# A change to a kernel

A Trainium2 kernel in raw Bass. Each change is traced through the code before it is run; then its result is given, and at the end why.

## The inputs

From the reference program:

~~~python
kernel_name = 'mk_gnn_resnorm_d4_gnn_r32_359e8f'
~~~

The reference program's inputs, by name, type and shape:

~~~text
x: float32 [3125, 256]
src: int32 [50000]
dst: int32 [50000]
edge_attr_10: float32 [50000, 10]
edge_attr_128: float32 [50000, 128]
edge_attr_4: float32 [50000, 4]
edge_attr_64: float32 [50000, 64]
L0_gnn_w_00_0: float32 [64, 64]
L0_gnn_w_11_0: float32 [64, 64]
L0_gnn_w_01_1: float32 [64, 64]
L0_gnn_w_10_1: float32 [64, 64]
L0_gnn_fc_w1: float32 [10, 64]
L0_gnn_fc_w2: float32 [64, 1]
L1_gnn_betas: float32 [4]
L2_gnn_u: float32 [64, 128]
L2_gnn_W1: float32 [448, 512]
L2_gnn_b1: float32 [512]
L2_gnn_W2: float32 [512, 256]
L2_gnn_b2: float32 [256]
L3_gnn_W_edge: float32 [128, 256]
L3_gnn_b_edge: float32 [256]
L3_gnn_W1: float32 [256, 256]
L3_gnn_b1: float32 [256]
L3_gnn_W2: float32 [256, 256]
L3_gnn_b2: float32 [256]
L3_gnn_eps: float32 []
L3_gnn_gamma: float32 [256]
L3_gnn_beta: float32 [256]
~~~

## The kernel

This version passes the check below. Parts that the changes do not touch are left out, as marked.

~~~python
import math
from contextlib import ExitStack
import concourse.bass as bass
from concourse import mybir
F32 = mybir.dt.float32
F16 = mybir.dt.float16
I32 = mybir.dt.int32
ALU = mybir.AluOpType
ACT = mybir.ActivationFunctionType
AX = mybir.AxisListType
P = 128
N = 3125
E = 50000
D = 256
MUL = 64
W = -(-N // P)
NPAD = W * P
# ... lines 18 to 20 left out
RING = 10
# ... lines 22 to 27 left out
PAIR_ITERS = -(-E // (SE * UNROLL))
# ... lines 29 to 45 left out
TROWS = NPAD + P
TABLES = 6
# ... lines 48 to 54 left out
GROUPS = [(g, min(4, W - g)) for g in range(0, W, 4)]
HID = 512
class Tally:
    def __init__(self, sem, base):
        self.sem, self.n = sem, base
    def link(self, eng, ins):
        ins.then_inc(self.sem, 1)
        self.n = self.n + 1
        eng.wait_ge(self.sem, self.n)
def wait_pos(eng, sem, value):
    if not (isinstance(value, int) and value <= 0):
        eng.wait_ge(sem, value)
def window(t, w):
    return t[:, bass.ds(w, 1), :].rearrange("p w d -> p (w d)")
def for_pairs(eng, body, n=W - 1):
# ... lines 70 to 79 left out
class Program:
    def __init__(self, nc, ctx, io):
        self.nc, self.ctx, self.io = nc, ctx, io
        self.sems = []
        self.ps = ctx.enter_context(nc.psum_tensor("ps", [P, 8, 512], F32))
        self.zeroed = nc.alloc_semaphore(name="zeroed")
        self.zero_count = 16 * (W + 1 + -(-TABLES * TROWS * 65 // (P * NPAD)))
        self.kept = nc.alloc_semaphore(name="kept")
# ... lines 88 to 90 left out
        self.X = self.sb(ctx, "X", [P, W, D])
        self.iota = self.sb(ctx, "iota", [P, P])
        self.lower = self.sb(ctx, "lower", [P, P])
        self.ident = self.sb(ctx, "ident", [P, P])
        self.ident16 = self.sb(ctx, "ident16", [P, P], F16)
        self.part = self.sb(ctx, "part", [P, 1])
# ... lines 97 to 103 left out
    def sb(self, ctx, name, shape, dt=F32):
        return ctx.enter_context(self.nc.sbuf_tensor(name, shape, dt))
    def sem(self, name):
        self.sems.append(self.nc.alloc_semaphore(name=name))
        return self.sems[-1]
    def end_stage(self):
        self.nc.clear_and_free_semaphores(self.sems)
        self.sems = []
        self.nc.all_engine_barrier()
    def setup(self):
        nc, io = self.nc, self.io
        dst_in, x_in = self.sem("su_dst_in"), self.sem("su_x_in")
        consts, chain, sums, zero_ready = self.sem("su_consts"), self.sem("su_chain"), self.sem("su_sums"), self.sem("su_zero_ready")
        part_ready, xpad = self.sem("su_part"), self.sem("su_xpad")
        pchain = self.sem("su_pchain")
        with ExitStack() as ctx:
            sb = lambda name, shape, dt=F32: self.sb(ctx, name, shape, dt)
            zeros = self.zeros
            ones = sb("ones", [P, P])
# ... lines 123 to 136 left out
            waits = sb("waits", [P, 2, W])
# ... lines 138 to 146 left out
            def _(sp):
                sp.dma_start(dst_all[:, :], io["dst_t"]).then_inc(dst_in, 16)
                sp.wait_ge(xpad, 1)
                sp.dma_start(self.X[:, 0:W - 1, :],
                             io["x"][0:(W - 1) * P, :].rearrange("(w p) d -> p w d", p=P)).then_inc(x_in, 16)
                sp.dma_start(self.X[0:TAIL, W - 1, :], io["x"][(W - 1) * P:N, :]).then_inc(x_in, 16)
                sp.wait_ge(zero_ready, 1)
                for w in range(ZEROED_FIRST):
                    sp.dma_start(self.count_rows[w], zeros[:]).then_inc(self.zeroed, 16)
                sp.wait_ge(x_in, 32)
# ... lines 157 to 176 left out
            def _(dve):
# ... lines 178 to 203 left out
                for h in range(2):
                    half = kept_of[:, h * PAIR_ITERS // 2:(h + 1) * PAIR_ITERS // 2, :]
# ... lines 206 to 224 left out
                for w in range(1, W + 1):
                    if w > 1:
                        last = nc.vector.tensor_tensor(osum[:], osum[:], late[:, (w - 1) % 2, :], ALU.add)
# ... lines 228 to 237 left out
            def _(pe):
                pe.wait_ge(consts, 1)
                pe.wait_ge(part_ready, 1)
                nc.tensor.matmul(self.ps[:, 0, 0:W + 1], ones[:], below[:], start=True,
                                 stop=True).then_inc(sums, 1)
# ... lines 243 to 257 left out
    def layer0_edges(self, ACC):
        nc, io, ps = self.nc, self.io, self.ps
# ... lines 260 to 262 left out
        hid_ready, silu_ready, rad_ready = self.sem("a_hid"), self.sem("a_silu"), self.sem("a_rad")
        factors, scaled, hot = self.sem("a_factors"), self.sem("a_scaled"), self.sem("a_hot")
        summed, added = self.sem("a_summed"), self.sem("a_added")
# ... lines 266 to 269 left out
        with ExitStack() as ctx:
# ... lines 271 to 273 left out
            rows = sb("rows", [P, RING, 2, D])
            fc1, fc2 = sb("fc1", [20, P]), sb("fc2", [P, 2])
            hid = sb("hid", [P, 2, P])
# ... lines 277 to 304 left out
            def loop(eng, body):
                body(0)
                with eng.Fori(1, PAIR_ITERS - 1) as i:
                    body(i)
                for i in range(PAIR_ITERS - 1, ITERS):
                    body(i)
            @block.sync
            def _(sp):
# ... lines 313 to 320 left out
                def body(i):
                    for b in range(UNROLL):
                        s, k, _ = step(i, b)
                        if isinstance(i, int) and s in zeroing:
                            piece, zero = zeroing[s]
                            sp.dma_start(piece, zero).then_inc(self.zeroed, 16)
                        wait_pos(sp, summed, 2 * (s - RING + 1))
                        o = sp.value_load(self.off[0:1, bass.ds(s, 1)], min_val=0, max_val=EP - SE)
                        sp.dma_start(rec[:, k, :, :], io["rec"][bass.ds(o, SE), :]
                                     .rearrange("(t p) c -> p t c", t=2)).then_inc(ld[k], 16)
                        sp.dma_start(emb[:, k, :], io["emb"][:, bass.ds(o, P)]).then_inc(ld[k], 16)
                sums = io["sums"].rearrange("(p r) c -> p (r c)", p=P)
# ... lines 333 to 371 left out
                def body(i):
                    for b in range(UNROLL):
                        s = i * UNROLL + b
                        if not (isinstance(s, int) and s + LEAD >= STEPS):
                            gather(i, b + LEAD)
                        if b in SOON and not (isinstance(i, int) and i == 0):
                            scatter(i, SOON.index(b))
# ... lines 379 to 419 left out
            def _(pe):
                pe.wait_ge(once, 64)
                def hidden(i, b):
                    s, k, it = step(i, b)
                    pe.wait_ge(ld[k], 32 * (it + 1))
                    wait_pos(pe, silu_ready, s)
                    nc.tensor.matmul(ps[:, 0, 0:P], fc1[:], emb[:, k, :], start=True,
                                     stop=True).then_inc(hid_ready, 1)
# ... lines 428 to 470 left out
            def _(dve):
# ... lines 472 to 516 left out
                def compare(i, b):
# ... lines 518 to 522 left out
                    for q in range(2):
# ... lines 524 to 528 left out
                        last = nc.vector.scalar_tensor_tensor(junk[:, q, :], key_row(b % 2, 0, 2), mine,
# ... lines 530 to 603 left out
    def norm_end(self, ctx, tag, Y):
        nc = self.nc
        st = self.sb(ctx, tag + "_st", [P, W, 6])
        mv = self.sb(ctx, tag + "_mv", [P, W, 2])
        std = self.sb(ctx, tag + "_std", [P, W])
        epsc = self.sb(ctx, tag + "_eps", [P, 1])
        var_ready, std_ready = self.sem(tag + "_var"), self.sem(tag + "_stdr")
        rec_ready, written = self.sem(tag + "_rec"), self.sem(tag + "_norm")
        stats_ready = self.sem(tag + "_stats")
        def scalar_part(act):
            act.wait_ge(var_ready, 1)
            nc.scalar.activation(std[:], mv[:, :, 1], ACT.Sqrt, bias=epsc[:]).then_inc(std_ready, 1)
        def vector_begin(dve):
            nc.vector.memset(epsc[:], 1.0e-5).then_inc(rec_ready, 1)
            dve.wait_ge(rec_ready, 1)
        def vector_part(dve, summed, count):
# ... lines 620 to 633 left out
    def layer0_nodes(self, ACC):
        nc, io, ps = self.nc, self.io, self.ps
        loaded, scaled = self.sem("b_loaded"), self.sem("b_scaled")
        turned, moved, mixed, resid = self.sem("b_turned"), self.sem("b_moved"), self.sem("b_mixed"), self.sem("b_resid")
        staged, vsums = self.sem("b_staged"), self.sem("b_vsums")
        tick = self.sem("b_tick")
        scale = 1.679177 / (math.sqrt(2.0 * MUL) * math.sqrt(64.0) * math.sqrt(16.0))
        with ExitStack() as ctx:
            wgt = self.sb(ctx, "wgt", [P, 2, MUL])
            stage = self.sb(ctx, "stage", [P, 2, 512])
            vsum = self.sb(ctx, "vsum", [P, 2, MUL])
            turn = self.sb(ctx, "turn", [P, 2, 512])
            Y = self.sb(ctx, "Yb", [P, W, D])
            scalar_part, vector_begin, vector_part, _ = self.norm_end(ctx, "bn", Y)
            block = ctx.enter_context(nc.Block())
            @block.sync
            def _(sp):
                sp.dma_start(wgt[0:MUL, 0, :], io["w_00_0"]).then_inc(loaded, 16)
                sp.dma_start(wgt[MUL:P, 0, :], io["w_11_0"]).then_inc(loaded, 16)
                sp.dma_start(wgt[0:MUL, 1, :], io["w_01_1"]).then_inc(loaded, 16)
                sp.dma_start(wgt[MUL:P, 1, :], io["w_10_1"]).then_inc(loaded, 16)
            @block.gpsimd
            def _(pool):
                self.late_pairs(pool, tick, range(0, WITH_NODES))
# ... lines 658 to 678 left out
            def _(act):
                act.wait_ge(loaded, 64)
                nc.scalar.mul(wgt[MUL:P, 0, :], wgt[MUL:P, 0, :], 1.0 / math.sqrt(3.0)).then_inc(scaled, 1)
                def move(w, k):
                    act.wait_ge(turned, w + 1)
                    wait_pos(act, mixed, w - 1)
                    nc.scalar.copy(turn[:, k, :], ps[:, k, :]).then_inc(moved, 1)
                for_pairs(act, move)
                move(W - 1, 0)
                scalar_part(act)
            @block.vector
            def _(dve):
# ... lines 691 to 701 left out
                def residual(w, k):
# ... lines 703 to 706 left out
                    ins = nc.vector.scalar_tensor_tensor(
# ... lines 708 to 715 left out
    def attention(self, layer, T, HS, betas, places, ss):
        nc, ps, H = self.nc, self.ps, self.X
# ... lines 718 to 720 left out
        scaled, turned, t_high, t_low = (self.sem(n + x) for x in ("scaled", "turned", "thigh", "tlow"))
        h_high, h_low = self.sem(n + "hhigh"), self.sem(n + "hlow")
        tick = self.sem(n + "tick0")
        with ExitStack() as ctx:
# ... lines 725 to 748 left out
            def _(pool):
                if layer == 0:
                    self.late_pairs(pool, tick, range(WITH_NODES, WITH_NODES + WITH_NORMS))
                def low(w, k):
                    pool.wait_ge(h_high, w + 1)
                    nc.gpsimd.tensor_tensor(window(HS[1], w), window(H, w), window(HS[0], w),
                                            ALU.subtract).then_inc(h_low, 1)
                for_pairs(pool, low)
                low(W - 1, 0)
            @block.vector
            def _(dve):
# ... lines 760 to 769 left out
                def low(w, k):
                    dve.wait_ge(t_high, w + 1)
                    part = bass.ds(w * P, P)
# ... lines 773 to 779 left out
            def _(pe):
                def turn(w, k):
                    pe.wait_ge(scaled, w + 1)
                    wait_pos(pe, t_low, w - 1)
                    for t in range(2):
                        last = nc.tensor.transpose(ps[:, k, t * P:(t + 1) * P], hn[:, k, t * P:(t + 1) * P],
                                                   self.ident[:])
                    last.then_inc(turned, 1)
                for_pairs(pe, turn)
                turn(W - 1, 0)
# ... lines 790 to 794 left out
        totalled, landed, consts, tick = (self.sem(n + x) for x in ("totalled", "landed", "consts", "tick"))
# ... lines 796 to 798 left out
        mixed, done, chain = (self.sem(n + x) for x in ("mixed", "done", "chain"))
        with ExitStack() as ctx:
# ... lines 801 to 806 left out
            first = self.sb(ctx, n + "first", [P, TABLES, P])
# ... lines 808 to 942 left out
            def _(act):
# ... lines 944 to 955 left out
                def totals(w, k):
# ... lines 957 to 960 left out
                    nc.scalar.copy(total[:, k, :, :], totals_ps(k)).then_inc(totalled, 1)
# ... lines 962 to 979 left out
                act.wait_ge(consts, 1)
# ... lines 981 to 996 left out
            def _(pool):
                nc.gpsimd.memset(floor[:], FLOOR).then_inc(consts, 1)
                nc.gpsimd.memset(attr[:, :, :, MUL:MUL + 1], 1.0).then_inc(consts, 1)
                def scatter(w, k):
# ... lines 1001 to 1004 left out
                    if not (isinstance(w, int) and w == 0):
                        pool.wait_ge(landed, 16 * TABLES * w)
# ... lines 1007 to 1022 left out
                else:
                    for_pairs(pool, scatter)
                    scatter(W - 1, 0)
                    pool.wait_ge(landed, 16 * TABLES * W)
            @block.vector
            def _(dve):
# ... lines 1029 to 1033 left out
                def logit(w, k, ahead=False, before=True):
# ... lines 1035 to 1039 left out
                    for c in range(NSC):
# ... lines 1041 to 1044 left out
                        nc.vector.scalar_tensor_tensor(L[:, k, cols], ps[:, c % 4, 0:SC], betas[:, layer:layer + 1],
                                                       L[:, k, cols], ALU.mult, ALU.add).then_inc(logits, 1)
# ... lines 1047 to 1051 left out
                    nc.vector.tensor_scalar(neg[:, k:k + 1], mx[:, k:k + 1], -1.0, None,
                                            ALU.mult).then_inc(max_ready, 1)
                def match(w, k):
                    dve.wait_ge(attr_in, 32 * (w + 1))
                    wait_pos(dve, merged, w - 1)
                    nc.vector.tensor_tensor(same[:, k, :, :], ids[:, k, :].rearrange("p (q e) -> p q e", q=TABLES),
                                            srcf[:, bass.ds(group(w), TABLES)].unsqueeze(2)
                                            .to_broadcast([P, TABLES, P]), ALU.is_equal).then_inc(matched, 1)
                def firsts(w, k):
                    dve.wait_ge(matched, w + 1)
                    nc.vector.tensor_tensor(first[:], same[:, k, :, :],
                                            self.lower[:].unsqueeze(1).to_broadcast([P, TABLES, P]),
                                            ALU.mult).then_inc(placing, 1)
                    dve.wait_ge(placing, 3 * w + 1)
                    nc.vector.tensor_reduce(earlier[:, k, :], first[:], AX.X, ALU.add).then_inc(placing, 1)
# ... lines 1067 to 1071 left out
                def spots(w, k):
                    dve.wait_ge(placing, 3 * w + 3)
                    nc.vector.tensor_tensor(spot[:, k, :], skip[:, k, :], away[:, bass.ds(group(w), TABLES)],
                                            ALU.mult).then_inc(spotted, 1)
                def places_of(w, k):
                    dve.wait_ge(spotted, w + 1)
                    wait_pos(dve, landed, 16 * TABLES * (w - 1))
                    nc.vector.tensor_tensor(place[:, k, :], spot[:, k, :], home[:, bass.ds(group(w), TABLES)],
                                            ALU.add).then_inc(placed, 1)
                def low(w, k, part):
# ... lines 1082 to 1085 left out
                    ins = nc.vector.tensor_tensor(parts[1][:, k, cols], Ex[:, cols], parts[0][:, k, cols],
# ... lines 1087 to 1089 left out
                def invert(w, k):
# ... lines 1091 to 1093 left out
                    t.link(dve, nc.vector.scalar_tensor_tensor(rden[:, k:k + 1], mx[:, k:k + 1], 0.1 * NO_EDGE,
                                                               rden[:, k:k + 1], ALU.is_gt, ALU.mult))
                def finish(w, k):
                    dve.wait_ge(mixed, w + 1)
                    nc.vector.tensor_scalar(window(H, at(w)), ps[:, 6 + k, 0:D], rden[:, k:k + 1], 0.0, ALU.mult,
# ... lines 1099 to 1117 left out
                if layer == 0:
                    dve.wait_ge(self.kept, 16)
                run(dve, window_part, W - 3)
                window_part(W - 3, 0, ahead=False)
                for part in range(LOWS):
                    low(W - 1, 0, part)
# ... lines 1124 to 1127 left out
    def prepare_attention(self, betas, places):
        nc, io = self.nc, self.io
        srcf, spare, home, away = places
        loaded, scaled, consts, homes = (self.sem("p_" + x) for x in ("in", "scaled", "consts", "homes"))
        with ExitStack() as ctx:
            base = self.sb(ctx, "p_base", [P, TABLES])
            dump = self.sb(ctx, "p_dump", [P, TABLES])
            src_i = self.sb(ctx, "p_src", [P, SUM_TILES], I32)
            block = ctx.enter_context(nc.Block())
            def by_table(t):
                return t[:].rearrange("p (g q) -> p g q", q=TABLES)
            @block.sync
            def _(sp):
                sp.dma_start(betas[:], io["betas"].to_broadcast([P, 4])).then_inc(loaded, 16)
                sp.dma_start(src_i[:], io["src_s"]).then_inc(loaded, 16)
                sp.dma_start(io["x_kept"].rearrange("(w p) d -> p w d", p=P), self.X[:]).then_inc(self.kept, 16)
            @block.gpsimd
            def _(pool):
                nc.gpsimd.iota(base[:], [[TROWS, TABLES]], base=0, channel_multiplier=0,
                               allow_small_or_imprecise_dtypes=True)
                nc.gpsimd.iota(dump[:], [[TROWS, TABLES]], base=NPAD, channel_multiplier=1,
                               allow_small_or_imprecise_dtypes=True).then_inc(consts, 1)
            @block.vector
            def _(dve):
                dve.wait_ge(loaded, 32)
                dve.wait_ge(consts, 1)
                nc.vector.tensor_scalar(betas[:], betas[:], 1.0 / (SN * SN), None, ALU.mult)
                nc.vector.tensor_copy(srcf[:], src_i[:]).then_inc(scaled, 1)
                dve.wait_ge(scaled, 1)
                nc.vector.tensor_scalar(spare[:], srcf[:], float(N), None, ALU.is_ge)
                every = lambda t: t[:].unsqueeze(1).to_broadcast([P, SUM_TILES // TABLES, TABLES])
# ... lines 1159 to 1197 stand in the diff
            W1a = sb("W1a", [MUL, HID])
            W1u = sb("W1u", [P, HID])
            W2 = sb("W2", [P, KH, D])
# ... lines 1201 to 1335 stand in the diff
        xg = [self.sem(f"h_rows_in{k}") for k in range(RING)]
        once, biased, stored, zeroed = (self.sem("h_" + x) for x in ("once", "biased", "stored", "zeroed"))
        edge_ready, pre_ready, msg_ready, hot = (self.sem("h_" + x) for x in ("edge", "pre", "msg", "hot"))
        summed, added, locals_ready, tick = (self.sem("h_" + x) for x in ("summed", "added", "locals", "tick"))
        with ExitStack() as ctx:
            sb = lambda name, shape, dt=F32: self.sb(ctx, name, shape, dt)
            We = sb("We", [P, D])
            be = sb("be", [P, D])
            XB = sb("XB", [P, W, D])
            sd = sb("h_sd", [P, RING, 2, 2], I32)
            attr = sb("h_attr", [P, RING, SE])
            rows = sb("h_rows", [P, RING, 2, D])
            pre = sb("h_pre", [P, 2, 2, D])
            msg = sb("h_msg", [P, 2, 2, D])
            dl = sb("h_dl", [P, 2, 2])
            oh = sb("h_oh", [P, 4, P])
            block = ctx.enter_context(nc.Block())
            def step(i, b):
                return i * UNROLL + b, b % RING, i * TURNS + b // RING
            def loop(eng, body):
                body(0)
                with eng.Fori(1, ITERS - 1) as i:
                    body(i)
                body(ITERS - 1)
            @block.sync
            def _(sp):
                sp.dma_start(We[:], io["W_edge"]).then_inc(once, 16)
                sp.dma_start(be[:], io["b_edge"].to_broadcast([P, D])).then_inc(once, 16)
# ... lines 1364 to 1367 left out
                def body(i):
                    for b in range(UNROLL):
                        s, k, _ = step(i, b)
                        wait_pos(sp, summed, s - RING + 1)
                        o = sp.value_load(self.off[0:1, bass.ds(s, 1)], min_val=0, max_val=EP - SE)
                        sp.dma_start(sd[:, k, :, :], io["sd"][bass.ds(o, SE), :]
                                     .rearrange("(p t) c -> p t c", t=2)).then_inc(ld[k], 16)
                        sp.dma_start(attr[:, k, :], io["attr128"][:, bass.ds(o, SE)]).then_inc(ld[k], 16)
                loop(sp, body)
            @block.gpsimd
            def _(pool):
                pool.wait_ge(stored, 16 * (W // 5))
                pool.sem_inc(tick, 1)
                def body(i):
                    for b in range(UNROLL):
                        _, k, it = step(i, b)
                        pool.wait_ge(ld[k], 32 * (it + 1))
                        pool.sem_inc(tick, 1)
                        for q in range(2):
                            pool.indirect_dma_start(
                                out=rows[:, k, q, :], out_offset=None, in_=io["rows3"],
                                in_offset=bass.IndirectOffsetOnAxis(ap=sd[:, k, q, 0:1], axis=0)).then_inc(xg[k], 16)
                loop(pool, body)
            @block.tensor
            def _(pe):
# ... lines 1393 to 1402 left out
                def body(i):
                    for b in range(UNROLL):
# ... lines 1405 to 1409 left out
                        wait_pos(pe, added, s - 1)
# ... lines 1411 to 1413 left out
                        last.then_inc(summed, 1)
# ... lines 1415 to 1417 left out
            def _(act):
                def body(i):
                    for b in range(UNROLL):
                        s = i * UNROLL + b
                        act.wait_ge(pre_ready, s + 1)
                        wait_pos(act, summed, s - 1)
                        nc.scalar.activation(msg[:, b % 2, :, :], pre[:, b % 2, :, :],
                                             ACT.Relu).then_inc(msg_ready, 1)
                loop(act, body)
            @block.vector
            def _(dve):
# ... lines 1429 to 1433 left out
                def local(i, b):
                    s, k, it = step(i, b)
                    dve.wait_ge(ld[k], 32 * (it + 1))
                    nc.vector.tensor_tensor(dl[:, b % 2, :], sd[:, k, :, 1],
                                            self.win_col[:, bass.ds(s, 1)].to_broadcast([P, 2]),
                                            ALU.subtract).then_inc(locals_ready, 1)
                def add(s, p):
                    w = dve.value_load(self.win[0:1, bass.ds(s, 1)], min_val=0, max_val=W - 1)
                    dve.wait_ge(summed, s + 1)
                    wait_pos(dve, added, s)
                    a = window(AGG, w)
                    nc.vector.tensor_tensor(a, a, ps[:, 2 + p, 0:D], ALU.add).then_inc(added, 1)
# ... lines 1446 to 1466 left out
    def layer3_nodes(self, AGG):
        nc, io, ps = self.nc, self.io, self.ps
        loaded, eps1, h_ready, turned, moved = (self.sem("i_" + x) for x in ("loaded", "eps1", "h", "turned", "moved"))
        z1, r1, z2, r2 = (self.sem("i_" + x) for x in ("z1", "r1", "z2", "r2"))
        chain, bvar, bstd, coef, act_done, back, resid = (self.sem("i_" + x) for x in (
# ... lines 1472 to 1474 left out
        with ExitStack() as ctx:
# ... lines 1476 to 1480 left out
            stage = sb("i_stage", [P, 4 * D])
# ... lines 1482 to 1489 left out
            Y = sb("Yi", [P, W, D])
            scalar_part, vector_begin, vector_part, written = self.norm_end(ctx, "last", Y)
            block = ctx.enter_context(nc.Block())
            def loop(eng, body):
                body(0, 4)
                with eng.Fori(1, W // 4) as i:
                    body(i, 4)
                body(W // 4, W % 4)
            @block.sync
            def _(sp):
                for name, tile in (("V1", V1), ("V2", V2)):
                    sp.dma_start(tile[:], io[name].rearrange("(t p) n -> p t n", p=P)).then_inc(loaded, 16)
                for name, tile in (("c1", c1), ("c2", c2), ("gamma", gamma), ("beta", beta)):
                    sp.dma_start(tile[:], io[name]).then_inc(loaded, 16)
                sp.dma_start(eps[:], io["eps"].to_broadcast([P, 1])).then_inc(loaded, 16)
                for w in range(0, W, 5):
                    sp.wait_ge(written, w + 5)
                    full = min(w + 5, W - 1)
                    sp.dma_start(io["out"][w * P:full * P, :].rearrange("(w p) d -> p w d", p=P),
                                 self.X[:, w:full, :]).then_inc(stored, 16)
                sp.dma_start(io["out"][(W - 1) * P:N, :], self.X[0:TAIL, W - 1, :]).then_inc(stored, 16)
                sp.wait_ge(stored, 16 * (W // 5 + 1))
            @block.vector
            def _(dve):
                vector_begin(dve)
                dve.wait_ge(loaded, 112)
# ... lines 1516 to 1518 left out
                def update(i, m):
                    wait_pos(dve, turned, 2 * i)
                    group = lambda x: x[:, bass.ds(i * 4, m), :].rearrange("p w d -> p (w d)")
                    nc.vector.scalar_tensor_tensor(stage[:, 0:m * D], group(self.X), eps[:], group(AGG),
                                                   ALU.mult, ALU.add).then_inc(h_ready, 1)
# ... lines 1524 to 1537 left out
                nc.vector.tensor_tensor(shf[:], beta[:], shf[:], ALU.subtract).then_inc(coef, 1)
                def residual(w, k):
                    dve.wait_ge(back, w + 1)
                    nc.vector.tensor_tensor(window(Y, w), ps[:, k, 0:D], window(self.X, w), ALU.add).then_inc(resid, 1)
# ... lines 1542 to 1545 left out
            def _(pe):
                pe.wait_ge(loaded, 112)
                def body(i, m):
                    n = m * P
                    pe.wait_ge(h_ready, i + 1)
                    for t in range(2):
# ... lines 1552 to 1554 left out
                        last.then_inc(turned, 1)
                    pe.wait_ge(moved, 2 * i + 2)
# ... lines 1557 to 1570 left out
                loop(pe, body)
                def turn(w, k):
                    pe.wait_ge(act_done, 2 * w + 2)
                    wait_pos(pe, resid, w - 1)
                    for h in range(2):
                        last = nc.tensor.transpose(ps[:, k, h * P:(h + 1) * P], zr[:, k, h, :], self.ident[:])
# ... lines 1577 to 1580 left out
            def _(act):
                act.wait_ge(loaded, 112)
                def body(i, m):
                    n = m * P
                    wait_pos(act, z1, 2 * i)
                    for t in range(2):
                        act.wait_ge(turned, 2 * i + t + 1)
                        nc.scalar.copy(hT[:, t, 0:n], ps[:, t, 0:n]).then_inc(moved, 1)
                    wait_pos(act, z2, 2 * i)
                    for h in range(2):
                        act.wait_ge(z1, 2 * i + h + 1)
                        nc.scalar.activation(gT[:, h, 0:n], ps[:, 2 + h, 0:n], ACT.Relu,
                                             bias=c1[:, h:h + 1]).then_inc(r1, 1)
                    for h in range(2):
                        act.wait_ge(z2, 2 * i + h + 1)
                        nc.scalar.activation(Z[:, h, bass.ds(i * 512, n)], ps[:, 4 + h, 0:n], ACT.Identity,
                                             bias=c2[:, h:h + 1]).then_inc(r2, 1)
                loop(act, body)
                act.wait_ge(bvar, 1)
                act.wait_ge(bn_eps, 1)
                nc.scalar.activation(bsd[:], bmv[:, :, 1], ACT.Sqrt, bias=beps[:]).then_inc(bstd, 1)
                act.wait_ge(coef, 1)
                def relu(w, k):
                    wait_pos(act, back, w - 1)
                    for h in range(2):
                        nc.scalar.activation(zr[:, k, h, :], Z[:, h, bass.ds(w * P, P)], ACT.Relu,
                                             bias=shf[:, h:h + 1], scale=mul[:, h:h + 1]).then_inc(act_done, 1)
                for_pairs(act, relu)
                relu(W - 1, 0)
                scalar_part(act)
def gnn_stack(nc, io):
    with ExitStack() as ctx:
        prog = Program(nc, ctx, io)
        with ExitStack() as inner:
            prog.zeros = prog.sb(inner, "zeros", [P, NPAD])
            prog.setup()
            prog.end_stage()
            ACC = prog.sb(inner, "ACC", [P, W * ACW])
            prog.layer0_edges(ACC)
            prog.end_stage()
            prog.layer0_nodes(ACC)
            prog.end_stage()
        with ExitStack() as inner:
            T = [prog.sb(inner, f"T{x}", [P, 2, NPAD], F16) for x in ("hi", "lo")]
            HS = [prog.sb(inner, f"H{x}", [P, W, D], F16) for x in ("hi", "lo")]
            betas = prog.sb(inner, "betas", [P, 4])
            squares = prog.sb(inner, "squares", [P, W])
            places = [prog.sb(inner, "p_" + x, [P, SUM_TILES]) for x in ("srcf", "spare", "home", "away")]
            prog.prepare_attention(betas, places)
            prog.end_stage()
# ... lines 1631 to 1638 stand in the diff
            AGG = prog.sb(inner, "AGG", [P, W, D])
            prog.layer3_edges(AGG)
            prog.end_stage()
            prog.layer3_nodes(AGG)
def kernel(**inputs):
    import numpy as np
    import concourse.bacc as bacc
    from concourse.bass_utils import run_bass_kernel_spmd
    nc = bacc.Bacc("TRN2", target_bir_lowering=False, num_devices=1)
    a = {name: np.asarray(value) for name, value in inputs.items()}
    src, dst = a["src"], a["dst"]
    spare = SUM_TILES * P - E
    src_in = np.concatenate([src, np.zeros(spare, src.dtype)])
    src_id = np.concatenate([src, np.full(spare, PAD_ID, src.dtype)])
    dst_id = np.concatenate([dst, np.full(spare, PAD_ID, dst.dtype)])
    rows = lambda v: np.concatenate([v, np.zeros((spare, v.shape[1]), v.dtype)])
    emb = rows(a["edge_attr_10"]).T
    arrays = {
        "x": a["x"],
        "x_blocks": np.concatenate([a["x"][:, :MUL]] + [a["x"][:, MUL + m::3] for m in range(3)], axis=1),
        "sd": np.stack([src_in, dst_id], axis=1),
        "rec": np.concatenate([src_in[:, None], dst_id[:, None],
                               rows(a["edge_attr_4"]).view(np.int32)], axis=1)[:EP],
# ... lines 1662 to 1666 left out
        "attr64": rows(a["edge_attr_64"]),
        "attr128": rows(a["edge_attr_128"]).T,
# ... lines 1669 to 1672 left out
        "u": a["L2_gnn_u"], "W1": a["L2_gnn_W1"], "b1": a["L2_gnn_b1"].reshape(4, P).T,
        "W2": a["L2_gnn_W2"], "b2": a["L2_gnn_b2"].reshape(1, D),
# ... lines 1675 to 1681 left out
    io = {name[3:]: nc.dram_tensor(name, v.shape, mybir.dt.from_np(v.dtype), kind="ExternalInput").ap()
          for name, v in arrays.items()}
    io["counts"] = nc.dram_tensor("counts", (CARRIED + NPAD, 1), F32, kind="Internal").ap()
    io["sums"] = nc.dram_tensor("sums", (TABLES * TROWS, 65), F32, kind="Internal").ap()
    io["x_kept"] = nc.dram_tensor("x_kept", (NPAD, D), F32, kind="Internal").ap()
# ... lines 1687 to 1691 left out
~~~

## The check

Each version is built for the chip and then run in the instruction-level simulator with its race detector on. The run must end, and the outputs must be finite and agree with the reference within bounds. A version can fail by a data race, a semaphore race, a deadlock, NaN or inf, wrong values, a read of memory that it has not written, or a refusal by the build. The simulator fills memory that was never written with NaN and refuses most reads of bytes that still belong to an earlier tile. The race detector takes semaphore waits and drains, with what follows from them, as order. Queue order serves between TensorE's matmuls and transposes, except in the row-tile case below; on another engine it does not order a compute instruction's write after an earlier compute instruction's read, whatever the distance. It also counts as data races, when nothing orders them, two engines on one PSUM bank and 32-partition quadrant, reads included; two matmuls from different row tiles of one tiling mode into one bank and quadrant; and two Pool instructions in which different Q7 cores both read or both write the same 16 partitions, the cores being counted from each operand's start partition. A wait on an engine's compute instruction covers its earlier compute instructions. Most reads of SBUF or PSUM bytes last written under another tensor's name are refused, padding included.

## Change 1, to the kernel above

~~~diff
--- before.py
+++ after.py
@@ -1159,39 +1159,20 @@
                 nc.vector.tensor_tensor(by_table(home), by_table(srcf), every(base), ALU.add).then_inc(homes, 1)
                 dve.wait_ge(homes, 1)
                 nc.vector.tensor_tensor(by_table(away), every(dump), by_table(home), ALU.subtract)
-    def add_norm(self):
-        nc = self.nc
-        summed = self.sem("e_summed")
-        loaded = [self.sem(f"e_loaded{k}") for k in range(W // 5)]
-        with ExitStack() as ctx:
-            Y = self.sb(ctx, "e_Y", [P, W, D])
-            scalar_part, vector_begin, vector_part, _ = self.norm_end(ctx, "e", Y)
-            block = ctx.enter_context(nc.Block())
-            @block.sync
-            def _(sp):
-                for k in range(W // 5):
-                    sp.dma_start(Y[:, 5 * k:5 * k + 5, :], self.io["x_kept"][5 * k * P:(5 * k + 5) * P, :]
-                                 .rearrange("(w p) d -> p w d", p=P)).then_inc(loaded[k], 16)
-            @block.scalar
-            def _(act):
-                scalar_part(act)
-            @block.vector
-            def _(dve):
-                vector_begin(dve)
-                for k in range(W // 5):
-                    dve.wait_ge(loaded[k], 16)
-                    five = slice(5 * k, 5 * k + 5)
-                    nc.vector.tensor_tensor(Y[:, five, :], self.X[:, five, :], Y[:, five, :],
-                                            ALU.add).then_inc(summed, 1)
-                vector_part(dve, summed, W // 5)
     def layer2_nodes(self):
         nc, io, ps = self.nc, self.io, self.ps
         C = MUL + 1
         KH = HID // P
-        loaded, u_ready, bias_sum, bias_ready = (self.sem("g_" + x) for x in ("loaded", "u", "bsum", "bias"))
-        tab_in, mean_ready, turned, moved = (self.sem("g_" + x) for x in ("tab", "mean", "turned", "moved"))
-        hid_ready, hid_moved, o_ready, resid, chain, consts, staged = (self.sem("g_" + x) for x in (
-            "hid", "hmoved", "o", "resid", "chain", "consts", "staged"))
+        kept_in = [self.sem(f"g_kept_in{g}") for g in range(len(GROUPS))]
+        tab_in = [self.sem(f"g_tab_in{g}") for g in range(len(GROUPS))]
+        loaded, b2_in, u_ready, bias_sum, bias_ready = (self.sem("g_" + x) for x in ("loaded", "b2", "u", "bsum", "bias"))
+        added, in_stats, in_var, in_std, in_inv, x_ready = (self.sem("g_" + x) for x in (
+            "added", "istats", "ivar", "istd", "iinv", "xready"))
+        mean_ready, turned, moved, hid_ready, hid_moved = (self.sem("g_" + x) for x in (
+            "mean", "turned", "moved", "hid", "hmoved"))
+        with_b2, o_ready, resid, out_stats, out_var, out_std, out_inv = (self.sem("g_" + x) for x in (
+            "withb2", "o", "resid", "ostats", "ovar", "ostd", "oinv"))
+        chain, consts = self.sem("g_chain"), self.sem("g_consts")
         with ExitStack() as ctx:
             sb = lambda name, shape, dt=F32: self.sb(ctx, name, shape, dt)
             W1x = sb("W1x", [P, 2, HID])
@@ -1201,135 +1182,219 @@
             ucol = sb("ucol", [P, 1])
             b1 = sb("b1", [P, KH])
             bias = sb("bias", [P, KH])
-            b2 = sb("b2", [1, D])
-            ones = sb("g_ones", [1, P])
-            tabs = sb("tabs", [P, 4, TABLES, C])
+            b2 = sb("b2", [P, D])
+            epsc = sb("g_eps", [P, 1])
+            tabs = sb("tabs", [P, W, TABLES, C])
             pair = sb("g_pair", [P, 4, 3, C])
             summ = sb("g_sum", [P, 4, C])
             inv = sb("g_inv", [P, 4])
             mean = sb("g_mean", [P, 4, P])
-            stage = sb("g_stage", [P, 4, D])
             xT = sb("xT", [P, 3, 4 * P])
             hid = sb("g_hidT", [P, KH, 4 * P])
             Y = sb("Yg", [P, W, D])
-            scalar_part, vector_begin, vector_part, _ = self.norm_end(ctx, "gn", Y)
+            st, mv, std = sb("g_st", [P, 2, W, 6]), sb("g_mv", [P, 2, W, 2]), sb("g_std", [P, 2, W])
             sums = io["sums"].rearrange("(t r) c -> t r c", t=TABLES)
             block = ctx.enter_context(nc.Block())
-            def loop(eng, body):
-                body(0, 4)
-                with eng.Fori(1, W // 4) as i:
-                    body(i, 4)
-                body(W // 4, W % 4)
+            last_group = len(GROUPS) - 1
             @block.sync
             def _(sp):
-                sp.dma_start(W1x[:], io["W1"][0:D, :].rearrange("(t p) n -> p t n", p=P)).then_inc(loaded, 16)
-                sp.dma_start(W1a[:], io["W1"][D:D + MUL, :]).then_inc(loaded, 16)
+                def kept(g):
+                    w, m = GROUPS[g]
+                    sp.dma_start(Y[:, w:w + m, :], io["x_kept"][w * P:(w + m) * P, :]
+                                 .rearrange("(w p) d -> p w d", p=P)).then_inc(kept_in[g], 16)
+                def tables(g):
+                    w, m = GROUPS[g]
+                    for x in range(w, w + m):
+                        sp.dma_start(tabs[:, x, :, :], sums[:, x * P:(x + 1) * P, :]
+                                     .rearrange("t p c -> p t c")).then_inc(tab_in[g], 16)
+                kept(0)
+                kept(1)
                 sp.dma_start(W1u[:], io["W1"][D + MUL:D + MUL + P, :]).then_inc(loaded, 16)
-                sp.dma_start(W2[:], io["W2"].rearrange("(t p) n -> p t n", p=P)).then_inc(loaded, 16)
                 sp.dma_start(ucol[:], io["u"][0:1, :].rearrange("o p -> p o"),
                              allow_slow_non_contiguous=True).then_inc(loaded, 16)
                 sp.dma_start(b1[:], io["b1"]).then_inc(loaded, 16)
-                sp.dma_start(b2[:], io["b2"]).then_inc(loaded, 16)
-                def body(i, m):
-                    wait_pos(sp, mean_ready, i)
-                    for w in range(m):
-                        sp.dma_start(tabs[:, w, :, :],
-                                     sums[:, bass.ds((i * 4 + w) * P, P), :].rearrange("t p c -> p t c")
-                                     ).then_inc(tab_in, 16)
-                loop(sp, body)
+                tables(0)
+                sp.dma_start(W1x[:], io["W1"][0:D, :].rearrange("(t p) n -> p t n", p=P)).then_inc(loaded, 16)
+                sp.dma_start(W1a[:], io["W1"][D:D + MUL, :]).then_inc(loaded, 16)
+                sp.dma_start(b2[:], io["b2"].to_broadcast([P, D])).then_inc(b2_in, 16)
+                sp.dma_start(W2[:], io["W2"].rearrange("(t p) n -> p t n", p=P)).then_inc(loaded, 16)
+                for g in range(1, len(GROUPS)):
+                    if g > 1:
+                        kept(g)
+                    tables(g)
             @block.gpsimd
             def _(pool):
-                def body(i, m):
-                    wait_pos(pool, turned, 3 * i)
-                    nc.gpsimd.tensor_copy(stage[:, 0:m, :], self.X[:, bass.ds(i * 4, m), :]).then_inc(staged, 1)
-                loop(pool, body)
+                def add_kept(g):
+                    w, m = GROUPS[g]
+                    pool.wait_ge(kept_in[g], 16)
+                    nc.gpsimd.tensor_tensor(self.X[:, w:w + m, :], self.X[:, w:w + m, :], Y[:, w:w + m, :],
+                                            ALU.add).then_inc(added, 1)
+                def add_b2(g):
+                    w, m = GROUPS[g]
+                    pool.wait_ge(x_ready, g + 1)
+                    nc.gpsimd.tensor_tensor(Y[:, w:w + m, :], self.X[:, w:w + m, :],
+                                            b2[:].unsqueeze(1).to_broadcast([P, m, D]),
+                                            ALU.add).then_inc(with_b2, 1)
+                add_kept(0)
+                add_kept(1)
+                pool.wait_ge(b2_in, 16)
+                for g in range(len(GROUPS)):
+                    add_b2(g)
+                    if g + 2 < len(GROUPS):
+                        add_kept(g + 2)
             @block.vector
             def _(dve):
-                vector_begin(dve)
-                nc.vector.memset(mean[:], 0.0)
-                nc.vector.memset(ones[:], 1.0).then_inc(consts, 1)
-                dve.wait_ge(consts, 1)
-                dve.wait_ge(loaded, 112)
-                dve.wait_ge(bias_sum, 1)
-                nc.vector.tensor_tensor(bias[:], ps[:, 7, 0:KH], b1[:], ALU.add).then_inc(bias_ready, 1)
-                def means(t, i, m):
-                    dve.wait_ge(tab_in, 64 * i + 16 * m)
-                    t.link(dve, nc.vector.tensor_tensor(pair[:, 0:m], tabs[:, 0:m, 0:3, :], tabs[:, 0:m, 3:6, :],
-                                                        ALU.add))
+                nc.vector.memset(epsc[:], 1.0e-5).then_inc(consts, 1)
+                nc.vector.memset(mean[:], 0.0).then_inc(consts, 1)
+                dve.wait_ge(consts, 2)
+                t = Tally(chain, 0)
+                def statistics(side, g, source, stats_ready, var_ready):
+                    w, m = GROUPS[g]
+                    for x in range(w, w + m):
+                        last = nc.vector.bn_stats(st[:, side, x, :], source[:, x, :])
+                    last.then_inc(stats_ready, 1)
+                    dve.wait_ge(stats_ready, g + 1)
+                    for x in range(w, w + m):
+                        last = nc.vector.bn_aggr(mv[:, side, x, :], st[:, side, x, :])
+                    last.then_inc(var_ready, 1)
+                def apply(side, g, source, std_ready, inv_ready):
+                    w, m = GROUPS[g]
+                    dve.wait_ge(std_ready, g + 1)
+                    nc.vector.reciprocal(std[:, side, w:w + m], std[:, side, w:w + m]).then_inc(inv_ready, 1)
+                    dve.wait_ge(inv_ready, g + 1)
+                    for x in range(w, w + m):
+                        last = nc.vector.tensor_scalar(self.X[:, x, :], source[:, x, :], mv[:, side, x, 0:1],
+                                                       std[:, side, x:x + 1], ALU.subtract, ALU.mult)
+                    return last
+                def enter(g):
+                    dve.wait_ge(added, g + 1)
+                    statistics(0, g, self.X, in_stats, in_var)
+                def entered(g):
+                    apply(0, g, self.X, in_std, in_inv).then_inc(x_ready, 1)
+                def means(g):
+                    w, m = GROUPS[g]
+                    dve.wait_ge(tab_in[g], 16 * m)
+                    tab = tabs[:, w:w + m]
+                    t.link(dve, nc.vector.tensor_tensor(pair[:, 0:m], tab[:, :, 0:3, :], tab[:, :, 3:6, :], ALU.add))
                     t.link(dve, nc.vector.tensor_tensor(summ[:, 0:m], pair[:, 0:m, 0, :], pair[:, 0:m, 1, :],
                                                         ALU.add))
                     t.link(dve, nc.vector.tensor_tensor(summ[:, 0:m], summ[:, 0:m], pair[:, 0:m, 2, :], ALU.add))
                     t.link(dve, nc.vector.tensor_scalar(inv[:, 0:m], summ[:, 0:m, MUL], 1.0, None, ALU.max))
                     t.link(dve, nc.vector.reciprocal(inv[:, 0:m], inv[:, 0:m]))
-                    wait_pos(dve, moved, 3 * i)
-                    for w in range(m):
-                        last = nc.vector.tensor_scalar(mean[:, w, 0:MUL], summ[:, w, 0:MUL], inv[:, w:w + 1], None,
+                    wait_pos(dve, turned, 3 * g)
+                    for x in range(m):
+                        last = nc.vector.tensor_scalar(mean[:, x, 0:MUL], summ[:, x, 0:MUL], inv[:, x:x + 1], None,
                                                        ALU.mult)
                     last.then_inc(mean_ready, 1)
-                def body(i, m):
-                    t = Tally(chain, i * 5)
-                    means(t, i, m)
-                    for w in range(m):
-                        dve.wait_ge(o_ready, 4 * i + w + 1)
-                        y = window(Y, 4 * i + w)
-                        nc.vector.tensor_tensor(y, ps[:, 5 + w % 2, 0:D], window(self.X, 4 * i + w),
+                def residuals(g):
+                    w, m = GROUPS[g]
+                    dve.wait_ge(with_b2, g + 1)
+                    for x in range(w, w + m):
+                        dve.wait_ge(o_ready, x + 1)
+                        nc.vector.tensor_tensor(Y[:, x, :], ps[:, 5 + x % 2, 0:D], Y[:, x, :],
                                                 ALU.add).then_inc(resid, 1)
-                loop(dve, body)
-                vector_part(dve, resid, W)
+                    dve.wait_ge(resid, w + m)
+                    statistics(1, g, Y, out_stats, out_var)
+                enter(0)
+                means(0)
+                entered(0)
+                dve.wait_ge(loaded, 80)
+                dve.wait_ge(bias_sum, 1)
+                nc.vector.tensor_tensor(bias[:], ps[:, 7, 0:KH], b1[:], ALU.add).then_inc(bias_ready, 1)
+                for g in range(len(GROUPS)):
+                    if g < last_group:
+                        enter(g + 1)
+                        means(g + 1)
+                        entered(g + 1)
+                    if g:
+                        apply(1, g - 1, Y, out_std, out_inv)
+                    residuals(g)
+                apply(1, last_group, Y, out_std, out_inv)
             @block.tensor
             def _(pe):
-                pe.wait_ge(loaded, 112)
-                pe.wait_ge(consts, 1)
-                for t in range(KH):
-                    last = nc.tensor.matmul(ps[:, 7, t:t + 1], W1u[:, t * P:(t + 1) * P], ucol[:], start=True,
+                pe.wait_ge(loaded, 80)
+                for h in range(KH):
+                    last = nc.tensor.matmul(ps[:, 7, h:h + 1], W1u[:, h * P:(h + 1) * P], ucol[:], start=True,
                                             stop=True)
                 last.then_inc(bias_sum, 1)
-                def body(i, m):
-                    n = m * P
-                    pe.wait_ge(staged, i + 1)
-                    for t in range(2):
-                        for w in range(m):
-                            last = nc.tensor.transpose(ps[:, t, w * P:(w + 1) * P],
-                                                       stage[:, w, t * P:(t + 1) * P], self.ident[:])
+                def turns(g):
+                    w, m = GROUPS[g]
+                    pe.wait_ge(x_ready, g + 1)
+                    wait_pos(pe, moved, 3 * g)
+                    for half in range(2):
+                        for x in range(m):
+                            last = nc.tensor.transpose(ps[:, half, x * P:(x + 1) * P],
+                                                       self.X[:, w + x, half * P:(half + 1) * P], self.ident[:])
                         last.then_inc(turned, 1)
-                    pe.wait_ge(mean_ready, i + 1)
-                    for w in range(m):
-                        last = nc.tensor.transpose(ps[:, 2, w * P:(w + 1) * P], mean[:, w, :], self.ident[:])
+                    pe.wait_ge(mean_ready, g + 1)
+                    for x in range(m):
+                        last = nc.tensor.transpose(ps[:, 2, x * P:(x + 1) * P], mean[:, x, :], self.ident[:])
                     last.then_inc(turned, 1)
-                    pe.wait_ge(moved, 3 * i + 3)
+                def hidden(g):
+                    n = GROUPS[g][1] * P
+                    pe.wait_ge(moved, 3 * g + 3)
                     for h in range(KH):
                         if h >= 2:
-                            pe.wait_ge(hid_moved, KH * i + h - 1)
+                            pe.wait_ge(hid_moved, KH * g + h - 1)
                         cols = slice(h * P, (h + 1) * P)
                         out = ps[:, 3 + h % 2, 0:n]
                         nc.tensor.matmul(out, W1x[:, 0, cols], xT[:, 0, 0:n], start=True, stop=False)
                         nc.tensor.matmul(out, W1x[:, 1, cols], xT[:, 1, 0:n], start=False, stop=False)
                         nc.tensor.matmul(out, W1a[:, cols], xT[0:MUL, 2, 0:n], start=False,
                                          stop=True).then_inc(hid_ready, 1)
-                    pe.wait_ge(hid_moved, KH * (i + 1))
-                    for w in range(m):
-                        wait_pos(pe, resid, 4 * i + w - 1)
-                        out = ps[:, 5 + w % 2, 0:D]
+                def outputs(g):
+                    w, m = GROUPS[g]
+                    pe.wait_ge(hid_moved, KH * (g + 1))
+                    for x in range(m):
+                        wait_pos(pe, resid, w + x - 1)
+                        out = ps[:, 5 + (w + x) % 2, 0:D]
                         for h in range(KH):
-                            nc.tensor.matmul(out, hid[:, h, w * P:(w + 1) * P], W2[:, h, :], start=h == 0, stop=False)
-                        nc.tensor.matmul(out, ones[:], b2[:], start=False, stop=True).then_inc(o_ready, 1)
-                loop(pe, body)
+                            last = nc.tensor.matmul(out, hid[:, h, x * P:(x + 1) * P], W2[:, h, :], start=h == 0,
+                                                    stop=h == KH - 1)
+                        last.then_inc(o_ready, 1)
+                turns(0)
+                hidden(0)
+                for g in range(len(GROUPS)):
+                    if g < last_group:
+                        turns(g + 1)
+                    outputs(g)
+                    if g < last_group:
+                        hidden(g + 1)
             @block.scalar
             def _(act):
+                def root(side, g, var_ready, std_ready):
+                    w, m = GROUPS[g]
+                    act.wait_ge(var_ready, g + 1)
+                    nc.scalar.activation(std[:, side, w:w + m], mv[:, side, w:w + m, 1], ACT.Sqrt,
+                                         bias=epsc[:]).then_inc(std_ready, 1)
+                def move(g):
+                    n = GROUPS[g][1] * P
+                    wait_pos(act, hid_ready, KH * g)
+                    for part in range(3):
+                        rows = P if part < 2 else MUL
+                        act.wait_ge(turned, 3 * g + part + 1)
+                        nc.scalar.copy(xT[0:rows, part, 0:n], ps[0:rows, part, 0:n]).then_inc(moved, 1)
+                def relu(g, h):
+                    w, m = GROUPS[g]
+                    wait_pos(act, o_ready, w)
+                    act.wait_ge(hid_ready, KH * g + h + 1)
+                    nc.scalar.activation(hid[:, h, 0:m * P], ps[:, 3 + h % 2, 0:m * P], ACT.Relu,
+                                         bias=bias[:, h:h + 1]).then_inc(hid_moved, 1)
+                act.wait_ge(consts, 1)
+                root(0, 0, in_var, in_std)
+                move(0)
                 act.wait_ge(bias_ready, 1)
-                def body(i, m):
-                    n = m * P
-                    wait_pos(act, o_ready, 4 * i)
-                    for t in range(3):
-                        rows = P if t < 2 else MUL
-                        act.wait_ge(turned, 3 * i + t + 1)
-                        nc.scalar.copy(xT[0:rows, t, 0:n], ps[0:rows, t, 0:n]).then_inc(moved, 1)
-                    for h in range(KH):
-                        act.wait_ge(hid_ready, KH * i + h + 1)
-                        nc.scalar.activation(hid[:, h, 0:n], ps[:, 3 + h % 2, 0:n], ACT.Relu,
-                                             bias=bias[:, h:h + 1]).then_inc(hid_moved, 1)
-                loop(act, body)
-                scalar_part(act)
+                for g in range(len(GROUPS)):
+                    relu(g, 0)
+                    if g < last_group:
+                        root(0, g + 1, in_var, in_std)
+                    if g:
+                        root(1, g - 1, out_var, out_std)
+                    for h in range(1, KH):
+                        relu(g, h)
+                    if g < last_group:
+                        move(g + 1)
+                root(1, last_group, out_var, out_std)
     def layer3_edges(self, AGG):
         nc, io, ps = self.nc, self.io, self.ps
         ld = [self.sem(f"h_edges_in{k}") for k in range(RING)]
@@ -1631,8 +1696,6 @@
             for layer in range(4):
                 prog.attention(layer, T, HS, betas, places, squares)
                 prog.end_stage()
-        prog.add_norm()
-        prog.end_stage()
         prog.layer2_nodes()
         prog.end_stage()
         with ExitStack() as inner:
~~~

### Trace

1. Hunks in order.
   - `add_norm` goes, and with it the `e_Y` buffer, the `e_loaded` waits and the stage end.
   - `layer2_nodes` gets new semaphores: 7 `kept_in`, 7 `tab_in`, a separate `b2_in`, and two sets for the statistics.
   - `b2` becomes [P, D], `tabs` [P, W, TABLES, C], `st/mv/std` get two sides, and `stage` and `ones` go.
   - SP: a new DMA order, with `loaded` still used for the weights.
   - Pool: `add_kept`, `add_b2`. DVE: input norm, means, residuals, output norm.
   - PE: bias matmuls in bank 7, turns in banks 0-2, hidden in 3-4, outputs in 5-6.
   - ACT: `root`, `move`, `relu`.
   - The driver drops the `add_norm` call.

2. Shapes and space. W = 25, so GROUPS has starts 0, 4, ..., 20 with m = 4 and (24, 1), 7 groups. `tabs` takes 25·6·65·4 = 39,000 bytes, `Y` and `X` 25,600 each, `hid` 8,192, `xT` 6,144, and the weights about 12 KiB. The printed sizes stay far below 208 KiB. The stage allocates 39 semaphores.

3. Kept rows. `x_kept` is written in `prepare_attention` with `self.kept`, and attention layer 0 has `dve.wait_ge(self.kept, 16)` before a barrier. Group g is one DMA with `then_inc(kept_in[g], 16)`, and Pool waits for 16. Each semaphore has a single DMA, so the wait has one meaning.

4. Tables. Group 0 issues four DMAs on `tab_in[0]` and DVE waits for `16 * m` = 64, which is all of them. Group 6 has one DMA and a wait for 16. `io["sums"]` was covered by `pool.wait_ge(landed, 16 * TABLES * W)` in the printed branch of attention. The other branch is left out.

5. Weights: which DMAs raise `loaded`? On SP: `W1u`, `ucol`, `b1`, then `W1x`, `W1a`, and after `b2` (which uses `b2_in`) `W2`. That is six DMAs, a total of 96. Before, there were seven with `b2`, and the wait was 112. Taking `b2` out leaves 96, but both `pe.wait_ge(loaded, 80)` and `dve.wait_ge(loaded, 80)` say 80.

6. Can anything hold the sixth DMA back until the waits are over? SP issues all of them with no wait in its whole block, so `W2` is in flight alongside the others. The Trainium skill's "DMA: Bandwidth & Descriptors" states that completion is not FIFO per issuing engine, and that DMAs in flight sharing one semaphore let a partial count be met by another DMA's engine completions. Of six DMAs worth 96, any mix of increments summing to 80 meets the wait. For example `W2`'s 16 may stand in for part of `W1a` or `ucol`. The wait is therefore ambiguous, on PE and on DVE alike.

7. Is there a later wait on `loaded` that repairs this? PE's first action is the wait for 80, then matmuls on `W1u` and `ucol`. `hidden` waits on `moved` and `hid_moved`; `outputs` waits on `hid_moved` and `resid`. None concerns `loaded`.

8. DVE input norm, group 0. `enter` waits `added` ≥ 1, then `bn_stats`, wait `in_stats` 1, `bn_aggr`, `in_var` 1. ACT `root` has `consts` ≥ 1 for `epsc`, whose memset is the first increment. Both `consts` increments come from DVE in order. `apply` waits `in_std`, then `in_inv`, and rewrites X in place. The read by `bn_stats` is covered by the `in_stats` wait.

9. Pool. `add_b2(g)` overwrites Y which `add_kept(g)` read. It waits `x_ready` ≥ g+1, which DVE raises after its `added` ≥ g+1, so the read is complete. The Pool operands all start at partition 0, so each core stays in its own partitions. `b2` is waited for by `b2_in` 16, one DMA.

10. Means. The next write of `mean` waits `turned` ≥ 3g; at g = 1 that is 3, which includes the mean transposes of group 0. `summ` was read by the final `tensor_scalar` of g-1; the `inv_ready` wait in `entered(g-1)` covers it before the next write. The Tally waits order the rest of the chain.

11. PSUM. Banks 0-2: `turns(g)` waits `moved` ≥ 3g. Banks 3-4: h = 2 at g = 0 waits `hid_moved` ≥ 1; `hidden(g+1)` follows `outputs(g)`, which waited for KH·(g+1). Banks 5-6: window 2 waits `resid` ≥ 1, so window 0's read of bank 5 is over. Bank 7 has one use. `xT` is rewritten after `hid_ready` ≥ 4g, `hid` after `o_ready` ≥ w.

12. Output norm. `apply(1, g-1)` writes X windows that PE and Pool read; DVE has already waited `o_ready` and `with_b2` for that group. Y reads by `bn_stats` come after `resid` ≥ w+m. These are closed.

13. Deadlock question, middle trip g = 1. DVE `entered(2)` needs `root(0, 2)`, which follows `relu(1, 0)`, which needs `hidden(1)`, after `outputs(0)`, which needs `resid` from `residuals(0)`, done in trip 0. `root(1, 0)` needs `out_var` 1, also from trip 0. Pool's `add_kept(2)` follows `add_b2(0)`. At g = 6 no next group is asked for. No cycle exists, and the 80 is reachable, so nothing hangs.

14. Weighing. Everything but the weight count closes. The value 80 out of 96 on one semaphore with all six DMAs in flight is present on every schedule, and the PE wait is the first thing PE does in the stage. The forecast is a semaphore race at `wait_ge(loaded, 80)`.

Verdict before the run: it fails with a semaphore race (chance of passing: 4 in 100).

### Result

The version failed with a semaphore race.

~~~text
SemaphoreRace: PE (I-22938) waits for semaphore $118 g_loaded >= 80, which can be met by SP (I-22474) (incremented it to 16), SP (I-22475) (incremented it to 32), SP (I-22476) (incremented it to 48), SP (I-22481) (incremented it to 64), SP (I-22482) (incremented it to 80) and also by SP (I-22475) (incremented it to 32), SP (I-22476) (incremented it to 48), SP (I-22481) (incremented it to 64), SP (I-22482) (incremented it to 80), SP (I-22484) (incremented it to 96): on hardware the wait may pass after either.
~~~

## Trying a fix

Steps 5 to 7 found this: six DMAs raise `g_loaded` to 96, while PE waits for 80, which SP I-22474 to I-22482 can meet, or those from I-22475 on with I-22484. Both 80s must become 96, which also orders `W2` before `outputs(0)`.

~~~diff
--- before.py
+++ after.py
@@ -1299,5 +1299,5 @@
                 means(0)
                 entered(0)
-                dve.wait_ge(loaded, 80)
+                dve.wait_ge(loaded, 96)
                 dve.wait_ge(bias_sum, 1)
                 nc.vector.tensor_tensor(bias[:], ps[:, 7, 0:KH], b1[:], ALU.add).then_inc(bias_ready, 1)
@@ -1313,5 +1313,5 @@
             @block.tensor
             def _(pe):
-                pe.wait_ge(loaded, 80)
+                pe.wait_ge(loaded, 96)
                 for h in range(KH):
                     last = nc.tensor.matmul(ps[:, 7, h:h + 1], W1u[:, h * P:(h + 1) * P], ucol[:], start=True,
~~~

The total of 96 can be reached only when `W1u`, `ucol`, `b1`, `W1x`, `W1a` and `W2` have all landed, so each wait has one meaning and every weight read is ordered. SP issues them without a wait, so no deadlock arises. No semaphore or buffer is added. A second fault hidden by the first is the remaining risk; the printed waits on X, Y, `mean` and the PSUM banks close on recount. Chance of passing: 90 in 100.

The patched version passed the check.

The run confirms the cause in the simulator; the patched version was not run on a chip. The patch cures the fault, with more order than needed: PE's bias matmuls read only `W1u` and `ucol`, but wait for all six DMAs. The 80 already asked for the worth of any five, so the patch adds one DMA's worth; `W2` itself is needed only from `outputs(0)` on. DVE's own 96 adds no order beyond `bias_sum`, which follows PE's wait, but an 80 left there, ahead of the `bias_sum` wait, would still be ambiguous by the same rule; no run tested either hunk alone.

## Why change 1 failed

The deciding rule is in the message, that different increments can meet the wait, and in the Trainium skill's page "DMA: Bandwidth & Descriptors": completion is not FIFO per issuing engine, and DMAs in flight on one semaphore can fill each other's count. A chip could therefore be harmed too, by stale operands; not run. Before the change seven DMAs made 112 and both waits asked for 112, the whole total.

The trace in hindsight. The forecast of the trace was right. Steps 5 and 6 decided it, and both hold. The passing run bears out step 13's reading that nothing hangs, and settles the closed doubts of steps 8 to 12, for the simulator only. In the patched version PE's wait for 96 at the head of its block orders the read of `W2[:, h, :]` too. Step 4 covered only the printed branch of attention, the other being left out.

To carry over. When a change reorders loads or moves one to another semaphore, recount the increments on each semaphore and compare them with every wait on it. An increment that a wait does not count is safe if it is ordered after the wait, or after the increments that the wait counts. Where all the DMAs can be in flight together, as here, neither holds, and the wait must ask for their full sum. A smaller value does not then pick out the DMAs issued first; if those needed earlier are to be waited for alone, they want their own semaphore.
